# A change to a kernel

A Trainium2 kernel in raw Bass. Each change is traced through the code before it is run; then its result is given, and at the end why.

## The inputs

From the reference program:

~~~python
kernel_name = 'mk_conv_attn_hybrid_d2_conv_nchw256_r2_8558f2'
~~~

The reference program's inputs, by name, type and shape:

~~~text
x: float32 [8, 128, 32, 32]
L0_conv_dw_w: float32 [128, 1, 3, 3]
L0_conv_dw_b: float32 [128]
L0_conv_om_w: float32 [216, 128]
L0_conv_om_b: float32 [216]
L0_conv_vp_w: float32 [128, 128]
L0_conv_vp_b: float32 [128]
L0_conv_op_w: float32 [128, 128]
L1_attn_Wq: float32 [128, 256]
L1_attn_bq: float32 [256]
L1_attn_Wk: float32 [128, 256]
L1_attn_bk: float32 [256]
L1_attn_Wv: float32 [128, 128]
L1_attn_bv: float32 [128]
L1_attn_Wo: float32 [128, 128]
L1_attn_bo: float32 [128]
L1_attn_rel_bias: float32 [8, 65]
L1_attn_ln1_g: float32 [128]
L1_attn_ln1_b: float32 [128]
L1_attn_W_lin: float32 [128, 128]
L1_attn_b_lin: float32 [128]
L1_attn_ln2_g: float32 [128]
L1_attn_ln2_b: float32 [128]
L1_ffn_Wr: float32 [128, 8]
L1_ffn_br: float32 [8]
L1_ffn_ln_g: float32 [8, 128]
L1_ffn_ln_b: float32 [8, 128]
L1_ffn_W1: float32 [8, 128, 512]
L1_ffn_b1: float32 [8, 512]
L1_ffn_W2: float32 [8, 512, 128]
L1_ffn_b2: float32 [8, 128]
~~~

## The kernel

This version passes the check below. Parts that the changes do not touch are left out, as marked.

~~~python
from contextlib import ExitStack
import concourse.bass as bass
from concourse import mybir
ALU = mybir.AluOpType
ACT = mybir.ActivationFunctionType
AX = mybir.AxisListType
F32 = mybir.dt.float32
I32 = mybir.dt.int32
BF16 = mybir.dt.bfloat16
U32 = mybir.dt.uint32
P = 128
IMAGES, SIDE = 8, 32
PIX = SIDE * SIDE
TOK = IMAGES * PIX
CH = 512
HALF = SIDE // 2
NCH = TOK // CH
TPC = CH // P
GROUPS, CG, K = 8, 16, 9
GK = GROUPS * K
WIN5 = 25
# ... lines 22 to 26 left out
UB = 4
# ... lines 28 to 38 left out
def sb(nc, st, name, shape, dt=F32):
    return st.enter_context(nc.sbuf_tensor(name, shape, dt))
def ps(nc, st, name, shape=(P, CH), dt=F32):
    return st.enter_context(nc.psum_tensor(name, list(shape), dt))
def sem(nc, st, name):
    return st.enter_context(nc.semaphore(name))
def front(nc, d, X, VP, OM, flag):
    with ExitStack() as st:
        ident = sb(nc, st, "f_ident", [P, P])
# ... lines 48 to 72 left out
        p_dw = [ps(nc, st, f"f_pdw{h}") for h in range(2)]
        p_stat = p_dw[0]
        p_val = [ps(nc, st, f"f_pval{h}") for h in range(2)]
        p_om = [ps(nc, st, f"f_pom{h}") for h in range(4)]
        x_in = [sem(nc, st, f"x_in{n}") for n in range(IMAGES // 2)]
        w_in = sem(nc, st, "w_in")
        cleared = sem(nc, st, "f_cleared")
# ... lines 80 to 99 left out
        with nc.Block() as block:
            @block.sync
            def _(sp):
                for dst, src in ((ident, "c_ident"), (g4, "c_group4"), (vpT, "vp_wT"), (omT, "om_wT"),
                                 (dww, "dw_w"), (dwb, "dw_b"), (vpb, "vp_b")):
                    sp.dma_start(dst[:], d[src]).then_inc(w_in, 16)
                sp.dma_start(omb[:], d["om_b"].partition_broadcast(P)).then_inc(w_in, 16)
                for n in range(IMAGES):
                    sp.dma_start(X[:, n * PIX:(n + 1) * PIX], d["x"][n]).then_inc(x_in[n // 2], 16)
            @block.gpsimd
            def _(pool):
                for b in xnp:
                    nc.gpsimd.memset(b[:], 0.0).then_inc(cleared, 1)
                nc.gpsimd.memset(eps[:], EPS).then_inc(cleared, 1)
                nc.gpsimd.memset(VP[:], 0.0).then_inc(cleared, 1)
            @block.scalar
            def _(act):
                act.wait_ge(cleared, 4)
# ... lines 118 to 120 left out
                act.wait_ge(w_in, 16 * 8)
# ... lines 122 to 139 left out
            def _(dve):
                dve.wait_ge(w_in, 16 * 8)
                for k in range(PT):
                    dve.tensor_scalar(diag[k][:], ident[:], dww[:, k:k + 1], None, ALU.mult).then_inc(shaped, 1)
                dve.tensor_copy(dwbb[:], dwb[:].to_broadcast([P, P])).then_inc(shaped, 1)
# ... lines 145 to 183 left out
                def offsets(n, j):
                    for q in range(4):
                        dve.wait_ge(om_done, n * 4 + q + 1)
                        dve.tensor_tensor(
                            OM[:, bass.ds(n * 8 + 2 * q, 2), :],
                            p_om[q][:, 0:6 * GK].rearrange("p (t c) -> p t c", t=2),
                            omb[:].rearrange("p (t c) -> p t c", t=1).to_broadcast([P, 2, 3 * GK]),
                            ALU.add).then_inc(om_out, 1)
                    dve.wait_ge(om_out, n * 4 + 4)
                    dve.tensor_reduce(fmax[:, bass.ds(n, 1)], OM[:, bass.ds(n * 8, 8), 0:2 * GK],
                                      AX.XY, ALU.max, apply_absolute_value=True).then_inc(folded, 1)
                def image(n, j):
                    taps(n, j)
                    if not isinstance(n, int) or n:
                        offsets(n - 1, 1 - j)
                images(dve, image)
                offsets(IMAGES - 1, 1)
                dve.wait_ge(folded, 2 * IMAGES + 3)
                dve.tensor_reduce(fone[:], fmax[:], AX.X, ALU.max).then_inc(stat, 1)
                dve.wait_ge(avg, 3)
                dve.tensor_reduce(ftop[:], p_stat[0:1, 0:P], AX.X, ALU.max).then_inc(stat, 1)
                dve.wait_ge(stat, 7)
                dve.tensor_scalar(flag[:], ftop[:], 1.0, None, ALU.is_gt).then_inc(stat, 1)
            @block.tensor
            def _(pe):
                pe.wait_ge(w_in, 16 * 8)
                pe.wait_ge(shaped, PT + 1)
                pe.matmul(p_val[1][:, 0:3 * GK], dwbb[:], omT[:], start=True, stop=True).then_inc(biased, 1)
                pe.wait_ge(stat, 1)
                pe.matmul(p_stat[:, 0:8], g4[:], mv[:, :, 0], start=True, stop=True).then_inc(avg, 1)
                pe.wait_ge(stat, 3)
                pe.matmul(p_stat[:, 8:16], g4[:], var[:], start=True, stop=True).then_inc(avg, 1)
                pe.wait_ge(folded, IMAGES + 3)
                pe.wait_ge(rooted, 1)
                def offsets(n, j):
                    if not isinstance(n, int) or n:
                        pe.wait_ge(om_out, n * 4)
                    for q in range(4):
                        pe.wait_ge(tap_done, n * TD + (TD - 1 + q // 2))
                        for t in range(2):
                            last = pe.matmul(p_om[q][:, t * 3 * GK:(t + 1) * 3 * GK],
                                             omin[j][:, (2 * q + t) * P:(2 * q + t + 1) * P], omT[:],
                                             start=True, stop=True)
                        last.then_inc(om_done, 1)
                def image(n, j):
                    pe.wait_ge(normed, n + 1)
                    if not isinstance(n, int) or n:
                        pe.wait_ge(val_out, n * 2)
                    for h in range(2):
                        pe.matmul(p_val[h][:], vpT[:],
                                  xnp[j][:, 1 + h * HALF:1 + (h + 1) * HALF, 1:1 + SIDE],
                                  start=True, stop=True).then_inc(val_done, 1)
                    for h in range(2):
                        if not isinstance(n, int) or n:
                            pe.wait_ge(tap_done, n * TD - TD + h + 1)
                        for k in range(PT):
                            last = pe.matmul(p_dw[h][:], diag[k][:],
                                             xnp[j][:, k // 3 + h * HALF:k // 3 + (h + 1) * HALF,
                                                    k % 3:k % 3 + SIDE],
                                             start=(k == 0), stop=(k == PT - 1))
                        last.then_inc(dw_done, 1)
                    if not isinstance(n, int) or n:
                        offsets(n - 1, 1 - j)
                images(pe, image)
                offsets(IMAGES - 1, 1)
                pe.wait_ge(stat, 6)
                pe.transpose(p_stat[0:1, 0:P], fone[:], ident[:]).then_inc(avg, 1)
def sample_fast(nc, d, X, VP, OM):
    ROWS = 3 * GROUPS * 5
    pool_taps = (1, 5, 8, 12, 15, 19, 22)
    dve_taps = [t for t in range(WIN5) if t not in pool_taps]
    TAPS = dict(a=dve_taps[1::2], b=dve_taps[0::2], c=pool_taps)
    kind = {t: k for k in TAPS for t in TAPS[k]}
    NA, NBT, NC = (len(TAPS[k]) for k in "abc")
    ND = NA + NBT
    LAGS = dict(a=4, c=7)
    CLOSE, TAKE = 11, 14
    ROUNDS = (8, 12, 16)
    with ExitStack() as st:
        ident = sb(nc, st, "s_ident", [P, P], BF16)
# ... lines 264 to 270 stand in the diff
        parts = sb(nc, st, "s_parts", [P, TPC, 5, 3, GROUPS * 5], BF16)
        AT = [sb(nc, st, f"s_AT{j}", [ROWS, 5, CH], BF16) for j in range(2)]
        prod_a = [sb(nc, st, f"s_pa{i}", [P, CH]) for i in range(3)]
        prod_b = [sb(nc, st, f"s_pb{i}", [P, CH]) for i in range(3)]
# ... lines 275 to 281 stand in the diff
        w_in = sem(nc, st, "s_w_in")
        zeroed = sem(nc, st, "s_zeroed")
        cast = sem(nc, st, "s_cast")
        cleared = sem(nc, st, "s_cleared")
        step = sem(nc, st, "s_step")
        coef = sem(nc, st, "s_coef")
        high = sem(nc, st, "s_high")
        left = sem(nc, st, "s_left")
        mid = sem(nc, st, "s_mid")
        low = sem(nc, st, "s_low")
        turned = sem(nc, st, "s_turned")
        stored = sem(nc, st, "s_stored")
        bc = sem(nc, st, "s_bc")
        mul = sem(nc, st, "s_mul")
        widened = sem(nc, st, "s_widened")
        mul_c = sem(nc, st, "s_mul_c")
        summed = sem(nc, st, "s_summed")
        sum_a = sem(nc, st, "s_sum_a")
        sum_c = sem(nc, st, "s_sum_c")
        outp = sem(nc, st, "s_outp")
        resid = sem(nc, st, "s_resid")
        STEPS = 5
        def known(c):
            return isinstance(c, int)
        def chunks(eng, chunk):
            chunk(0, 0, 0)
            chunk(1, 1, 0)
            with eng.Fori(1, IMAGES - 1) as n:
                chunk(n * 2, 0, n)
                chunk(n * 2 + 1, 1, n)
            chunk(NCH - 2, 0, IMAGES - 1)
            chunk(NCH - 1, 1, IMAGES - 1)
        def window(n, h, t):
            y, x = t // 5, t % 5
            return VP[:, bass.ds(n, 1), h * HALF + y:h * HALF + y + HALF, x:x + SIDE] \
                .rearrange("p o a b -> p (o a) b")
# ... lines 318 to 332 stand in the diff
                            b = TAPS["b"].index(t)
                            pool.wait_ge(mul, c * ND + dve_taps.index(t) + 1)
                            if b == 1:
                                if not known(c) or c >= 2:
                                    pool.wait_ge(outp, c - 1)
                                before = prod_b[0][:]
                            else:
                                pool.wait_ge(summed, c * (NBT - 1) + b - 1)
                                before = acc[j][:]
                            nc.gpsimd.tensor_tensor(acc[j][:], before, prod_b[b % 3][:], ALU.add)\
                              .then_inc(summed, 1)
                        if kind[t] == "c":
                            i = TAPS["c"].index(t)
                            k = (j * NC + i) % 2
                            pool.wait_ge(widened, c * NC + i + 1)
                            if not known(c) or c * NC + i >= 2:
                                pool.wait_ge(sum_c, c * NC + i - 1)
                            nc.gpsimd.tensor_tensor(
                                prod_c[k][:].rearrange("p (a b) -> p a b", a=HALF),
                                wide[k][:].rearrange("p (a b) -> p a b", a=HALF),
                                window(n, j, t), ALU.mult).then_inc(mul_c, 1)
                chunks(pool, chunk)
            @block.scalar
# ... lines 356 to 362 stand in the diff
                   .then_inc(cast, 1)
                def take_high(c):
                    act.wait_ge(coef, c * 9 + 9)
                    if not known(c) or c:
                        act.wait_ge(turned, c * 3)
                    for t in range(TPC):
# ... lines 369 to 380 stand in the diff
                    act.wait_ge(turned, c * 3 + r + 1)
                    q, w = 2 * r, min(2, 5 - 2 * r)
                    act.activation(AT[j][:, q:q + w], p_tr[0:ROWS, 0:w], ACT.Copy).then_inc(stored, 1)
                def chunk(c, j, n):
                    for t in range(WIN5):
                        ahead = not known(c) or c + 1 < NCH
                        if ahead and t == 0:
                            take_high(c + 1)
                        if ahead and t == 5:
                            take_mid(c + 1)
                        if ahead and t in (13, 16, 20):
                            store_rows(c + 1, 1 - j, (13, 16, 20).index(t))
                        if kind[t] == "c":
                            i = TAPS["c"].index(t)
                            act.wait_ge(bc, c * WIN5 + t + 1)
                            if not known(c) or c * NC + i >= 2:
# ... lines 397 to 402 stand in the diff
                    store_rows(0, 0, r)
                chunks(act, chunk)
            @block.vector
            def _(dve):
                flat = "p r t k -> p r (t k)"
                WEIGHT_STEPS = 17
                def weights(c, k):
                    om = OM[:, bass.ds(c * TPC, TPC), :]
                    oy, ox, m = om[:, :, 0:GK], om[:, :, GK:2 * GK], om[:, :, 2 * GK:3 * GK]
                    b = c * STEPS
                    if k == 0:
                        dve.scalar_tensor_tensor(MY[:, 2], oy, 0.0, m, ALU.max, ALU.mult)
                        dve.scalar_tensor_tensor(MY[:, 0], oy, 0.0, m, ALU.min, ALU.mult).then_inc(step, 1)
                    elif k == 1:
                        dve.wait_ge(step, b + 1)
                        dve.tensor_tensor(MY[:, 1], m, MY[:, 2], ALU.subtract).then_inc(step, 1)
                    elif k == 2:
                        dve.wait_ge(step, b + 2)
                        dve.tensor_tensor(MY[:, 1], MY[:, 1], MY[:, 0], ALU.add).then_inc(step, 1)
                    elif k < 6:
                        if k == 3:
                            dve.wait_ge(step, b + 3)
                        for r, q, op in (((0, 2, ALU.max), (1, 2, ALU.max)), ((2, 2, ALU.max), (0, 0, ALU.min)),
                                         ((1, 0, ALU.min), (2, 0, ALU.min)))[k - 3]:
                            ins = dve.scalar_tensor_tensor(PR[:, r, q], ox, 0.0, MY[:, r], op, ALU.mult)
                        if k == 5:
                            ins.then_inc(step, 1)
                    elif k == 6:
                        dve.wait_ge(step, b + 4)
                        dve.tensor_tensor(PR[:, :, 1].rearrange(flat), MY[:].rearrange(flat),
                                          PR[:, :, 2].rearrange(flat), ALU.subtract).then_inc(step, 1)
                    elif k == 7:
                        dve.wait_ge(step, b + 5)
                        dve.tensor_tensor(PR[:, :, 1].rearrange(flat), PR[:, :, 1].rearrange(flat),
                                          PR[:, :, 0].rearrange(flat), ALU.add)
# ... lines 438 to 444 stand in the diff
                        else:
                            dve.wait_ge(cleared, c + 1)
# ... lines 447 to 454 stand in the diff
                                          ALU.subtract).then_inc(left, 1)
                def split_low(c):
                    dve.wait_ge(mid, c + 1)
                    dve.tensor_tensor(parts[:, :, :, 2], rest[:], parts[:, :, :, 1], ALU.subtract)\
                       .then_inc(low, 1)
                def multiply(c, n, h, t):
                    dve.wait_ge(bc, c * WIN5 + t + 1)
                    if kind[t] == "a":
                        a = TAPS["a"].index(t)
                        out = prod_a[a % 3]
                        if not known(c) or c * NA + a >= 3:
                            dve.wait_ge(sum_a, c * NA + a - 2)
                    else:
                        b = TAPS["b"].index(t)
                        out = prod_b[b % 3]
                        if b >= 3:
                            dve.wait_ge(summed, c * (NBT - 1) + max(b - 3, 1))
                        elif not known(c) or c:
                            dve.wait_ge(summed, c * (NBT - 1) + b - 2)
                    dve.tensor_tensor(out[:].rearrange("p (a b) -> p a b", a=HALF),
                                      p_bc[t % NB][:].rearrange("p (a b) -> p a b", a=HALF),
                                      window(n, h, t), ALU.mult).then_inc(mul, 1)
                def residual(c, j):
                    dve.wait_ge(outp, c + 1)
                    cols = X[:, bass.ds(c * CH, CH)]
                    dve.tensor_tensor(cols, cols, p_out[j][:], ALU.add).then_inc(resid, 1)
                def chunk(c, j, n):
                    for t in range(WIN5):
                        if kind[t] != "c":
                            multiply(c, n, j, t)
                        if not known(c) or c + 1 < NCH:
                            if t == 1:
                                split_rest(c + 1)
                            if t == 5:
                                split_low(c + 1)
                        if (not known(c) or c + 2 < NCH) and 5 <= t < 5 + WEIGHT_STEPS:
                            weights(c + 2, t - 5)
                        if t == TAKE and (not known(c) or c):
                            residual(c - 1, 1 - j)
                dve.wait_ge(cast, 2)
                for k in range(WEIGHT_STEPS):
                    weights(0, k)
                split_rest(0)
                split_low(0)
                for k in range(WEIGHT_STEPS):
                    weights(1, k)
                chunks(dve, chunk)
                residual(NCH - 1, 1)
            @block.tensor
            def _(pe):
                pe.wait_ge(cast, 2)
                def turn(c, r):
                    if r == 0:
                        pe.wait_ge(low, c + 1)
                    if not known(c) or c * 3 + r:
                        pe.wait_ge(stored, c * 3 + r)
                    for q in range(2 * r, min(2 * r + 2, 5)):
                        for t in range(TPC):
                            last = pe.transpose(p_tr[0:ROWS, q % 2, t * P:(t + 1) * P],
                                                parts[:, t, q].rearrange("p a b -> p (a b)"), ident[:])
                    last.then_inc(turned, 1)
                def spread(c, j, t):
                    if t % 10 == 0:
                        pe.wait_ge(stored, c * 3 + t // 10 + 1)
                    b = (t - NB) % WIN5
                    back = 0 if t >= NB else 1
                    if not known(c) or c >= back:
                        if kind[b] == "c":
                            pe.wait_ge(widened, c * NC + (TAPS["c"].index(b) + 1 - back * NC))
                        else:
                            pe.wait_ge(mul, c * ND + (dve_taps.index(b) + 1 - back * ND))
                    pe.matmul(p_bc[t % NB][:], sel[:, t % 5, :], AT[j][:, t // 5, :],
                              start=True, stop=True).then_inc(bc, 1)
                def sum_up(c, j, t):
                    if kind[t] == "a":
                        a = TAPS["a"].index(t)
                        pe.wait_ge(mul, c * ND + dve_taps.index(t) + 1)
                        if a == 0 and (not known(c) or c >= 2):
                            pe.wait_ge(resid, c - 1)
                        pe.matmul(p_out[j][:], opT[:], prod_a[a % 3][:], start=(a == 0), stop=False)\
                          .then_inc(sum_a, 1)
                    else:
                        i = TAPS["c"].index(t)
                        pe.wait_ge(mul_c, c * NC + i + 1)
                        pe.matmul(p_out[j][:], opT[:], prod_c[(j * NC + i) % 2][:], start=False, stop=False)\
                          .then_inc(sum_c, 1)
                def close(c, j):
                    pe.wait_ge(summed, c * (NBT - 1) + (NBT - 1))
                    pe.matmul(p_out[j][:], opT[:], acc[j][:], start=False, stop=True).then_inc(outp, 1)
                def sums_due(c, j, t):
                    for k in "ac":
                        b = t - LAGS[k]
                        if b < 0 and kind[b + WIN5] == k and (not known(c) or c):
                            sum_up(c - 1, 1 - j, b + WIN5)
                        if 0 <= b < WIN5 and kind[b] == k:
                            sum_up(c, j, b)
                def chunk(c, j, n):
                    for t in range(WIN5):
                        spread(c, j, t)
                        sums_due(c, j, t)
                        if t in ROUNDS and (not known(c) or c + 1 < NCH):
                            turn(c + 1, ROUNDS.index(t))
                        if t == CLOSE and (not known(c) or c):
                            close(c - 1, 1 - j)
                for r in range(3):
                    turn(0, r)
                chunks(pe, chunk)
                for t in range(max(LAGS.values())):
                    for k in "ac":
                        b = t + WIN5 - LAGS[k]
                        if b < WIN5 and kind[b] == k:
                            sum_up(NCH - 1, 1, b)
                close(NCH - 1, 1)
def sample_general(nc, d, X, VP, OM, flag):
    TPI = PIX // P
    with ExitStack() as st:
        ident = sb(nc, st, "g_ident", [P, P])
        opT = sb(nc, st, "g_opT", [P, P])
        line = sb(nc, st, "g_line", [P, SIDE])
        pix = sb(nc, st, "g_pix", [P, TPI, 2])
        kern = sb(nc, st, "g_kern", [P, 2, GK])
        pos = sb(nc, st, "g_pos", [P, 2, GK])
        W = [sb(nc, st, f"g_W{a}", [P, GK, SIDE]) for a in range(2)]
        outer = sb(nc, st, "g_outer", [P, SIDE, SIDE])
        AG = sb(nc, st, "g_AG", [P, PIX])
        AGT = sb(nc, st, "g_AGT", [P, TPI, P])
        VC = sb(nc, st, "g_VC", [P, PIX])
        VT = sb(nc, st, "g_VT", [P, TPI, P])
        S = sb(nc, st, "g_S", [P, P])
        ST = sb(nc, st, "g_ST", [P, P])
        p_tr = [ps(nc, st, f"g_ptr{i}") for i in range(2)]
        p_s = ps(nc, st, "g_ps", (P, P))
        p_st = ps(nc, st, "g_pst", (P, P))
        p_o = ps(nc, st, "g_po", (P, P))
        w_in = sem(nc, st, "g_w_in")
        image = sem(nc, st, "g_image")
        vturn = sem(nc, st, "g_vturn")
        vout = sem(nc, st, "g_vout")
# ... lines 593 to 605 left out
        with nc.Block() as block:
            @block.sync
            def _(sp):
                far = sp.value_load(flag[0:1, 0:1])
                with sp.If(far > 0):
                    for n in range(IMAGES):
                        sp.dma_start(X[:, n * PIX:(n + 1) * PIX], d["x"][n]).then_inc(w_in, 16)
                    for dst, src in ((ident, "c_ident"), (opT, "op_wT"), (pix, "c_pixel"), (kern, "c_kernel"),
                                     (line, "c_line")):
                        sp.dma_start(dst[:], d[src]).then_inc(w_in, 16)
                sp.nop()
            @block.vector
            def _(dve):
                far = dve.value_load(flag[0:1, 0:1])
                with dve.If(far > 0):
                    dve.wait_ge(w_in, 16 * (IMAGES + 5))
                    with dve.Fori(0, IMAGES) as n:
# ... lines 623 to 626 left out
                        with dve.Fori(0, TPI) as t:
# ... lines 628 to 634 left out
                            for a in range(2):
                                dve.tensor_tensor(
                                    W[a][:], pos[:, a].rearrange("p (k o) -> p k o", o=1)
                                    .to_broadcast([P, GK, SIDE]),
                                    line[:].rearrange("p (o s) -> p o s", o=1).to_broadcast([P, GK, SIDE]),
                                    ALU.subtract).then_inc(dist, 1)
                            dve.wait_ge(tent, c * 2 + 2)
                            dve.tensor_tensor(
                                W[0][:], W[0][:], OM[:, bass.ds(c, 1), 2 * GK:3 * GK]
                                .rearrange("p o k -> p k o").to_broadcast([P, GK, SIDE]),
                                ALU.mult).then_inc(part, 1)
                            with dve.Fori(0, GROUPS) as g:
                                cg = c * GROUPS + g
                                dve.wait_ge(turned, cg * 2)
                                for k in range(K):
                                    wy = W[0][:, bass.ds(g * K + k, 1), :].rearrange("p o s -> p s o")\
                                        .to_broadcast([P, SIDE, SIDE])
                                    wx = W[1][:, bass.ds(g * K + k, 1), :].to_broadcast([P, SIDE, SIDE])
# ... lines 653 to 661 left out
                            dve.wait_ge(applied, c * GROUPS + GROUPS)
# ... lines 663 to 670 left out
            def _(act):
                far = act.value_load(flag[0:1, 0:1])
                with act.If(far > 0):
                    with act.Fori(0, IMAGES) as n:
                        for h in range(2):
                            act.wait_ge(vturn, n + 1)
                            act.activation(VT[:, h * 4:h * 4 + 4].rearrange("p m c -> p (m c)"), p_tr[h][:],
                                           ACT.Copy).then_inc(vout, 1)
                        with act.Fori(0, TPI) as t:
                            c = n * TPI + t
                            for a in range(2):
                                act.wait_ge(dist, c * 2 + a + 1)
                                act.activation(W[a][:], W[a][:], ACT.Abs).then_inc(moved, 1)
                                act.wait_ge(moved, c * (2 + 2 * GROUPS) + a + 1)
                                act.activation(W[a][:], W[a][:], ACT.Relu, bias=1.0, scale=-1.0)\
                                   .then_inc(tent, 1)
                            with act.Fori(0, GROUPS) as g:
                                cg = c * GROUPS + g
                                act.wait_ge(applied, cg)
                                for h in range(2):
                                    act.wait_ge(turned, cg * 2 + h + 1)
                                    act.activation(AGT[:, h * 4:h * 4 + 4].rearrange("p m c -> p (m c)"),
                                                   p_tr[h][:], ACT.Copy).then_inc(moved, 1)
                act.nop()
            @block.tensor
            def _(pe):
                far = pe.value_load(flag[0:1, 0:1])
                with pe.If(far > 0):
                    pe.wait_ge(w_in, 16 * (IMAGES + 5))
                    with pe.Fori(0, IMAGES) as n:
                        pe.wait_ge(image, n + 1)
                        pe.wait_ge(moved, n * (TPI * (2 + 2 * GROUPS)))
                        for m in range(TPI):
                            last = pe.transpose(p_tr[m // 4][:, (m % 4) * P:(m % 4 + 1) * P],
                                                VC[:, m * P:(m + 1) * P], ident[:])
                        last.then_inc(vturn, 1)
                        with pe.Fori(0, TPI) as t:
                            c = n * TPI + t
                            with pe.Fori(0, GROUPS) as g:
                                cg = c * GROUPS + g
# ... lines 711 to 713 left out
                                for m in range(TPI):
                                    last = pe.transpose(p_tr[m // 4][:, (m % 4) * P:(m % 4 + 1) * P],
                                                        AG[:, m * P:(m + 1) * P], ident[:])
                                    if m % 4 == 3:
                                        last.then_inc(turned, 1)
                                pe.wait_ge(moved, c * (2 + 2 * GROUPS) + 2 + 2 * g + 2)
# ... lines 720 to 725 left out
                            pe.transpose(p_st[:], S[:], ident[:]).then_inc(sturn, 1)
# ... lines 727 to 742 left out
class Constants:
    def __init__(self, nc, st):
        self.center = sb(nc, st, "k_center", [P, P])
        self.ones = sb(nc, st, "k_ones", [P, P])
        self.ident = sb(nc, st, "k_ident", [P, P])
        self.eps = sb(nc, st, "k_eps", [P, 1])
def token_norm(nc, d, X, XA, const):
    LAGS = 1
    with ExitStack() as st:
        center, ones, eps = const.center, const.ones, const.eps
        sq = [sb(nc, st, f"n_sq{k}", [P, CH]) for k in range(4)]
        p_c = [ps(nc, st, f"n_pc{k}") for k in range(4)]
        p_v = [ps(nc, st, f"n_pv{k}") for k in range(4)]
        w_in = sem(nc, st, "n_w_in")
        cleared = sem(nc, st, "n_cleared")
# ... lines 758 to 762 left out
        with nc.Block() as block:
            @block.sync
            def _(sp):
                for dst, src in ((center, "c_center"), (ones, "c_ones"), (const.ident, "c_ident")):
                    sp.dma_start(dst[:], d[src]).then_inc(w_in, 16)
            @block.gpsimd
            def _(pool):
                nc.gpsimd.memset(eps[:], EPS).then_inc(cleared, 1)
                nc.gpsimd.memset(XA[:, :, 0:REACH], 0.0).then_inc(cleared, 1)
                nc.gpsimd.memset(XA[:, :, REACH + PIX:], 0.0).then_inc(cleared, 1)
            @block.tensor
            def _(pe):
                pe.wait_ge(w_in, 48)
# ... lines 776 to 787 left out
            def _(act):
                act.preload_act_table_set("natural_log_exp_and_others")
                act.wait_ge(cleared, 3)
# ... lines 791 to 813 left out
def attention(nc, d, XA, const):
# ... lines 815 to 818 left out
    US = NU // NS
    NB = US * UB
    NT = 2 * UB
    ROWS = CH + 2 * REACH
    with ExitStack() as st:
        ident = const.ident
# ... lines 825 to 834 left out
        Q = [sb(nc, st, f"a_Q{j}", [P, 2, NB, 4, QB]) for j in range(2)]
        KT = [sb(nc, st, f"a_KT{j}", [P, 2, PADA]) for j in range(2)]
        V = [sb(nc, st, f"a_V{j}", [QW, NB, HEADS, VW]) for j in range(2)]
# ... lines 838 to 843 left out
        p_s = ps(nc, st, "a_ps", (P, 2, CH))
        p_t = ps(nc, st, "a_pt", (P, 2, NT // 2, P))
        p_m = [ps(nc, st, f"a_pm{k}") for k in range(3)]
        p_o = ps(nc, st, "a_po")
        toeplitz = nc.dram_tensor("toeplitz", [4, QB, 2, QW], F32, kind="Internal").ap()
        w_in = sem(nc, st, "a_w_in")
        rel_in = sem(nc, st, "a_rel_in")
        masked = sem(nc, st, "a_masked")
        cleared = sem(nc, st, "a_cleared")
# ... lines 853 to 918 left out
        with nc.Block() as block:
            @block.sync
            def _(sp):
                for dst, src in ((wq, "wq"), (wk, "wk"), (wv, "wv"), (wo, "wo"), (bq, "bq"),
                                 (bk, "bk"), (bo, "bo")):
                    sp.dma_start(dst[:], d[src]).then_inc(w_in, 16)
                sp.dma_start(bv[:], d["bv"].partition_broadcast(P)).then_inc(w_in, 16)
                sp.wait_ge(masked, 1)
                flat = [[QB * 2 * QW, 4], [2 * QW + 1, QB], [1, 2 * REACH + 1]]
                sp.dma_start(toeplitz.rearrange("r i h w -> (r i) (h w)"),
                             bias[1][:, 0].rearrange("p h w -> p (h w)")).then_inc(rel_in, 16)
                sp.wait_ge(rel_in, 16)
                for hh in range(2):
# ... lines 932 to 934 left out
                    sp.dma_start(dst, src).then_inc(rel_in, 16)
                sp.wait_ge(rel_in, 48)
                for c in range(UB):
                    sp.dma_start(bias[1][:, c].rearrange("p h w -> p (h w)"),
                                 toeplitz.rearrange("r i h w -> (r i) (h w)")).then_inc(rel_in, 16)
            @block.gpsimd
            def _(pool):
                nc.gpsimd.memset(bias[1][:, 0], NEG).then_inc(masked, 1)
                nc.gpsimd.memset(Q[0][:], 0.0).then_inc(cleared, 1)
                for j in range(2):
                    nc.gpsimd.memset(KT[j][:, :, 0:REACH], 0.0).then_inc(cleared, 1)
                    nc.gpsimd.memset(KT[j][:, :, REACH + PIX:], 0.0).then_inc(cleared, 1)
                    nc.gpsimd.memset(V[j][:, :, :, DV:VW], 1.0).then_inc(cleared, 1)
                nc.gpsimd.memset(Q[1][:], 0.0).then_inc(cleared, 1)
# ... lines 949 to 955 left out
            def _(pe):
                pe.wait_ge(w_in, 16 * NW)
                pe.wait_ge(cleared, 8)
# ... lines 959 to 997 left out
                def turn(t, u):
                    for b in range(2):
                        for k in range(NT // 2):
# ... lines 1001 to 1004 left out
                            last = pe.transpose(p_t[0:QW, b, k, :], E[u % 2][:, o, :], ident[:])
# ... lines 1006 to 1020 left out
                def turn_out(t, u):
# ... lines 1022 to 1024 left out
                    pe.transpose(p_o[:, HEADS * VW:HEADS * VW + P], O[u % 2][:], ident[:])\
# ... lines 1026 to 1067 left out
            def _(act):
                act.wait_ge(w_in, 16 * NW)
                act.wait_ge(cleared, 8)
# ... lines 1071 to 1084 left out
                def copy_pt(t, u):
# ... lines 1086 to 1088 left out
                    act.activation(PT[u % 2][:, NT // 2:, :], p_t[0:QW, 1], ACT.Copy).then_inc(pt_act, 1)
                def copy_out(t, place, u):
                    act.wait_ge(oturned, t + 1)
                    act.activation(OT[place % 2][:, u * P:(u + 1) * P],
                                   p_o[:, HEADS * VW:HEADS * VW + P], ACT.Copy).then_inc(ostored, 1)
# ... lines 1094 to 1113 left out
            def _(dve):
                dve.wait_ge(w_in, 16 * NW)
                dve.wait_ge(cleared, 8)
# ... lines 1117 to 1119 left out
                def take(item, number, bank, need, ring, kj, kh, n, h):
# ... lines 1121 to 1126 left out
                    elif kind == "v":
                        dve.tensor_tensor(V[ring][:, m * UB:(m + 1) * UB, :, 0:DV],
                                          p_m[bank][0:QW].rearrange("p (b h w) -> p b h w", b=UB, h=HEADS),
                                          bv[0:QW].rearrange("p (o h w) -> p o h w", o=1, h=HEADS)
                                          .to_broadcast([QW, UB, HEADS, DV]), ALU.add).then_inc(dve_took, 1)
# ... lines 1132 to 1154 left out
                def scale(t, u):
# ... lines 1156 to 1161 left out
                    dve.tensor_tensor(O[u % 2][:].rearrange("p (h w) -> p h w", h=HEADS), po[:, :, 0:DV],
                                      rsum[:, u % 2, :].rearrange("p (h o) -> p h o", o=1)
                                      .to_broadcast([P, HEADS, DV]), ALU.mult).then_inc(scaled, 1)
# ... lines 1165 to 1191 left out
def feed_forward(nc, d, X, XA, const):
    LAGS = 4
    with ExitStack() as st:
# ... lines 1195 to 1204 left out
        p_c1 = [ps(nc, st, f"l_pc1{k}") for k in range(2)]
        p_c2 = [ps(nc, st, f"l_pc2{k}") for k in range(2)]
        p_v1 = ps(nc, st, "l_pv1")
        p_v2 = ps(nc, st, "l_pv2")
        p_l = ps(nc, st, "l_pl")
        w_in = sem(nc, st, "l_w_in")
# ... lines 1211 to 1218 left out
        with nc.Block() as block:
            @block.sync
            def _(sp):
                for dst, src in ((lin, "w_lin"), (vec, "mid_vec")):
                    sp.dma_start(dst[:], d[src]).then_inc(w_in, 16)
            @block.tensor
            def _(pe):
                pe.wait_ge(w_in, 32)
# ... lines 1227 to 1264 left out
            def _(act):
                act.preload_act_table_set("natural_log_exp_and_others")
                act.wait_ge(w_in, 32)
# ... lines 1268 to 1296 left out
            def _(dve):
                dve.wait_ge(w_in, 32)
# ... lines 1299 to 1322 left out
def dispatch(nc, d, X, const, ew, table, slots):
    LAGS = 4
    NT = 2 * TPC
    GRP = NCH // 2
    NR = 21
    with ExitStack() as st:
        center, ones, ident, eps = const.center, const.ones, const.ident, const.eps
# ... lines 1330 to 1354 left out
        both = sb(nc, st, "m_both", [P, NT, EXPERTS])
# ... lines 1356 to 1368 left out
        p_c1 = [ps(nc, st, f"m_pc1{k}") for k in range(2)]
        p_c2 = [ps(nc, st, f"m_pc2{k}") for k in range(2)]
        p_v1 = ps(nc, st, "m_pv1")
        p_v2 = ps(nc, st, "m_pv2")
        p_t = ps(nc, st, "m_pt")
        p_r = ps(nc, st, "m_pr")
        COUNTS = NT * EXPERTS
        w_in = sem(nc, st, "m_w_in")
        cleared = sem(nc, st, "m_cleared")
# ... lines 1378 to 1394 left out
        with nc.Block() as block:
            @block.sync
            def _(sp):
                for dst, src in ((wr, "wr"), (upper, "c_upper"), (full, "c_full"), (num, "c_number"), (region, "c_region"),
                                 (dest, "c_dest"), (pad, "c_pad"), (part, "c_partition"), (blk, "c_block"),
                                 (spare, "c_spare")):
                    sp.dma_start(dst[:], d[src]).then_inc(w_in, 16)
                sp.dma_start(br[:], d["br"].partition_broadcast(P)).then_inc(w_in, 16)
                for dst, src in ((ew.w1, "w1"), (ew.w2, "w2"), (ew.lng, "ln_g"),
                                 (ew.lnb, "ln_b"), (ew.b1, "b1")):
                    sp.dma_start(dst[:], d[src]).then_inc(ew_in, 16)
                sp.dma_start(ew.b2[:].rearrange("p e c -> p (e c)"), d["b2_row"].partition_broadcast(P))\
                  .then_inc(ew_in, 16)
            @block.gpsimd
            def _(pool):
                nc.gpsimd.memset(total[:], 0.0).then_inc(cleared, 1)
                for h in range(2):
                    for c in range(2):
                        nc.gpsimd.memset(pay[c][h][:, :, P:ROW], 0.0).then_inc(cleared, 1)
                tick = sb(nc, st, "m_tick", [1, 2])
                nc.gpsimd.memset(tick[:], 0.0).then_inc(cleared, 1)
                pool.wait_ge(cleared, 6)
# ... lines 1417 to 1431 left out
                pool.wait_ge(w_in, 16 * NW)
# ... lines 1433 to 1439 left out
            def _(pe):
                def step(s, place, h):
                    k = place % 2
                    c = s - 4
                    if within(c):
# ... lines 1445 to 1447 left out
                        for t in range(TPC):
                            last = pe.transpose(p_t[:, t * P:(t + 1) * P], xn[k][:, t * P:(t + 1) * P],
                                                ident[:])
# ... lines 1451 to 1459 left out
                    if within(c):
# ... lines 1461 to 1469 left out
                        if not some(c, 1):
                            pe.wait_ge(w_in, 16 * NW)
                        for t in range(TPC):
                            o = (k * TPC + t) * EXPERTS
# ... lines 1474 to 1504 left out
            def _(act):
                act.preload_act_table_set("natural_log_exp_and_others")
                act.wait_ge(cleared, 6)
# ... lines 1508 to 1517 left out
                def step(s, place, h):
                    k = place % 2
                    c = s - 4
                    if within(c):
# ... lines 1522 to 1527 left out
                        for w in range(2):
                            act.activation(pay[w][place // 2][:, k * TPC:(k + 1) * TPC, 0:P],
                                           p_t[:].rearrange("p (t c) -> p t c", t=TPC), ACT.Copy)\
# ... lines 1531 to 1541 left out
            def _(dve):
                dve.wait_ge(cleared, 6)
# ... lines 1544 to 1547 left out
                def choose(g):
# ... lines 1549 to 1562 left out
                    numb = num[:].rearrange("p (o e) -> p o e", o=1).to_broadcast([P, NT, EXPERTS])
                    for c in range(2):
                        dve.tensor_tensor(hot[:, c], numb, fidx[:, :, c:c + 1].to_broadcast([P, NT, EXPERTS]),
# ... lines 1566 to 1572 left out
                def place_rows(g, h):
# ... lines 1574 to 1591 left out
                    dve.tensor_tensor(at[:], at[:], dst[:, 0:1, :].to_broadcast([P, NT, EXPERTS]), ALU.add)\
# ... lines 1593 to 1611 left out
                def step(s, place, h):
# ... lines 1613 to 1618 left out
                    if within(c):
                        dve.wait_ge(judged, c + 1)
                        if not some(c, 1):
                            dve.wait_ge(w_in, 16 * NW)
                        dve.tensor_tensor(LT[:, k * TPC:(k + 1) * TPC, :],
                                          p_r[:, k * TPC * EXPERTS:(k + 1) * TPC * EXPERTS]
                                          .rearrange(tiles, t=TPC),
                                          br[:].rearrange("p (o e) -> p o e", o=1)
                                          .to_broadcast([P, TPC, EXPERTS]), ALU.add).then_inc(read, 1)
# ... lines 1628 to 1682 left out
def experts(nc, const, ew, table, slots, picks):
    with ExitStack() as st:
        ident, w1, w2, b1, b2 = const.ident, ew.w1, ew.w2, ew.b1, ew.b2
# ... lines 1686 to 1691 left out
        p_x = [ps(nc, st, f"e_px{j}") for j in range(2)]
        p_h = [ps(nc, st, f"e_ph{j}") for j in range(2)]
        p_y = [ps(nc, st, f"e_py{j}") for j in range(2)]
# ... lines 1695 to 1704 left out
        cleared = sem(nc, st, "e_cleared")
        ticked = sem(nc, st, "e_ticked")
        with nc.Block() as block:
            @block.sync
            def _(sp):
                def load(b, j):
                    row = sp.value_load(table[0:1, 0, bass.ds(b, 1)], min_val=0, max_val=SLOTS - P)
                    sp.dma_start(rows[j][:], slots[bass.ds(row, P), :]).then_inc(rows_in[j], 16)
                for b in range(NBX):
                    load(b, b)
                with sp.Fori(1, BLOCKS // NBX) as i:
                    for j in range(NBX):
                        sp.wait_ge(sent[j], i * 16)
                        load(i * NBX + j, j)
            @block.gpsimd
            def _(pool):
                tick = sb(nc, st, "e_tick", [1, 2])
                nc.gpsimd.memset(tick[:], 0.0).then_inc(cleared, 1)
                pool.wait_ge(cleared, 1)
# ... lines 1724 to 1736 left out
            def _(pe):
                def turn_x(b, j, i):
                    pe.wait_ge(rows_in[j], (i + 1) * 16)
                    pe.transpose(p_x[j % 2][:, 0:P], rows[j][:, 0:P], ident[:]).then_inc(x_turned, 1)
# ... lines 1741 to 1771 left out
            def _(act):
                def scale_out(b, j):
                    act.wait_ge(biased, b + 1)
                    act.activation(yw[j][:], yb[j][:], ACT.Copy, scale=rows[j][:, P + 1:P + 2])\
# ... lines 1776 to 1822 left out
def combine(nc, const, ew, X, picks, out):
    NB = 3
    with ExitStack() as st:
        y = [[sb(nc, st, f"c_y{c}{j}", [P, TPC, P]) for j in range(NB)] for c in range(2)]
        o = [sb(nc, st, f"c_o{j}", [P, CH]) for j in range(NB)]
        p_t = [ps(nc, st, f"c_pt{j}") for j in range(NB)]
        y_in, stored, base = ew.loaded[:NB], ew.loaded[NB:2 * NB], 16 * (BLOCKS // NBX)
        both = sem(nc, st, "c_both")
        turned = sem(nc, st, "c_turned")
        added = sem(nc, st, "c_added")
        with nc.Block() as block:
            @block.sync
            def _(sp):
                for c in range(NCH):
                    j = c % NB
                    if c >= NB:
                        sp.wait_ge(turned, c - NB + 1)
                    for k in range(2):
                        src = picks[k * TOK + c * CH:k * TOK + (c + 1) * CH, :]
                        sp.dma_start(y[k][j][:], src.rearrange("(t p) c -> p t c", p=P)).then_inc(y_in[j], 16)
            @block.vector
            def _(dve):
                for c in range(NCH + 1):
                    if c < NCH:
                        j = c % NB
                        dve.wait_ge(y_in[j], base + 32 * (c // NB + 1))
                        dve.tensor_tensor(y[0][j][:], y[0][j][:], y[1][j][:], ALU.add).then_inc(both, 1)
                    if c:
                        b = c - 1
                        dve.wait_ge(turned, b + 1)
                        if b >= NB:
                            dve.wait_ge(stored[b % NB], base + 16 * (b // NB))
                        dve.tensor_tensor(o[b % NB][:], p_t[b % NB][:], X[:, b * CH:(b + 1) * CH], ALU.add)\
                           .then_inc(added, 1)
            @block.tensor
            def _(pe):
                for c in range(NCH):
                    j = c % NB
                    pe.wait_ge(both, c + 1)
                    if c >= NB:
                        pe.wait_ge(added, c - NB + 1)
                    for t in range(TPC):
                        last = pe.transpose(p_t[j][:, t * P:(t + 1) * P], y[0][j][:, t, :], const.ident[:])
                    last.then_inc(turned, 1)
            @block.scalar
            def _(act):
                for c in range(NCH):
                    act.wait_ge(added, c + 1)
                    act.dma_start(out[c // 2, :, (c % 2) * CH:(c % 2 + 1) * CH], o[c % NB][:])\
                       .then_inc(stored[c % NB], 16)
                for j in range(NB):
                    act.wait_ge(stored[j], base + 16 * len(range(j, NCH, NB)))
# ... lines 1875 to 1902 left out
def arrays_of(inp):
# ... lines 1904 to 1909 left out
    om = g("L0_conv_om_w").reshape(GROUPS, 3 * K, P)
    ob = g("L0_conv_om_b").reshape(GROUPS, 3 * K)
# ... lines 1912 to 1917 left out
    n["c_ident"] = np.eye(P, dtype=np.float32)
    n["c_group4"] = np.kron(np.eye(P // 4), np.full((4, 4), 0.25)).astype(np.float32)
    sel = np.zeros((3, GROUPS, 5, 5, P), np.float32)
    for g_ in range(GROUPS):
        for b in range(5):
            sel[:, g_, b, b, g_ * CG:(g_ + 1) * CG] = 1
    n["c_select"] = sel.reshape(3 * GROUPS * 5, 5, P)
# ... lines 1925 to 1946 left out
    n["c_dest"] = (np.arange(TOK, dtype=np.int32).reshape(NCH // 2, 2 * TPC, P).transpose(2, 0, 1)[:, :, None]
# ... lines 1948 to 1957 left out
    point = np.tile(np.arange(K), GROUPS)
# ... lines 1959 to 1973 left out
~~~

## The check

Each version is built for the chip and then run in the instruction-level simulator with its race detector on. The run must end, and the outputs must be finite and agree with the reference within bounds. A version can fail by a data race, a semaphore race, a deadlock, NaN or inf, wrong values, a read of memory that it has not written, or a refusal by the build. The simulator fills memory that was never written with NaN and refuses most reads of bytes that still belong to an earlier tile. The race detector takes semaphore waits and drains, with what follows from them, as order. Queue order serves between TensorE's matmuls and transposes, except in the row-tile case below; on another engine it does not order a compute instruction's write after an earlier compute instruction's read, whatever the distance. It also counts as data races, when nothing orders them, two engines on one PSUM bank and 32-partition quadrant, reads included; two matmuls from different row tiles of one tiling mode into one bank and quadrant; and two Pool instructions in which different Q7 cores both read or both write the same 16 partitions, the cores being counted from each operand's start partition. A wait on an engine's compute instruction covers its earlier compute instructions. Most reads of SBUF or PSUM bytes last written under another tensor's name are refused, padding included.

## Change 1, to the kernel above

~~~diff
--- before.py
+++ after.py
@@ -264,7 +264,6 @@
         sel = sb(nc, st, "s_sel", [ROWS, 5, P], BF16)
         opT = sb(nc, st, "s_opT", [P, P])
         zero = sb(nc, st, "s_zero", [P, 1])
-        A = sb(nc, st, "s_A", [P, TPC, GROUPS, WIN5])
         MY = sb(nc, st, "s_MY", [P, 3, TPC, GK])
         PR = sb(nc, st, "s_PR", [P, 3, 3, TPC, GK])
         rest = sb(nc, st, "s_rest", [P, TPC, 5, GROUPS * 5])
@@ -275,7 +274,9 @@
         prod_c = [sb(nc, st, f"s_pc{i}", [P, CH]) for i in range(2)]
         wide = [sb(nc, st, f"s_wide{i}", [P, CH]) for i in range(2)]
         acc = [sb(nc, st, f"s_acc{j}", [P, CH]) for j in range(2)]
-        NB = 5
+        NB = 3
+        p_A = ps(nc, st, "s_A", (P, 2 * CH))
+        A = p_A[:, 0:TPC * GROUPS * WIN5].rearrange("p (t g w) -> p t g w", t=TPC, g=GROUPS)
         p_bc = [ps(nc, st, f"s_pbc{i}") for i in range(NB)]
         p_out = [ps(nc, st, f"s_pout{j}") for j in range(2)]
         p_tr = ps(nc, st, "s_ptr", (P, 2, CH), BF16)
@@ -318,15 +319,13 @@
         with nc.Block() as block:
             @block.sync
             def _(sp):
-                sp.dma_start(A[:].rearrange("p t g w -> p (t g w)")[:, 0:P], d["c_ident"]).then_inc(w_in, 16)
+                sp.dma_start(prod_a[0][:, 0:P], d["c_ident"]).then_inc(w_in, 16)
                 sp.dma_start(opT[:], d["op_wT"]).then_inc(w_in, 16)
                 sp.dma_start(PR[0:ROWS].rearrange("p a b t k -> p (a b t k)")[:, 0:5 * P],
                              d["c_select"].rearrange("r b c -> r (b c)")).then_inc(w_in, 16)
             @block.gpsimd
             def _(pool):
                 nc.gpsimd.memset(zero[:], 0.0).then_inc(zeroed, 1)
-                pool.wait_ge(cast, 2)
-                nc.gpsimd.memset(A[:], 0.0).then_inc(cleared, 1)
                 def chunk(c, j, n):
                     for t in range(WIN5):
                         if kind[t] == "b" and t != TAPS["b"][0]:
@@ -356,7 +355,7 @@
             def _(act):
                 act.wait_ge(w_in, 48)
                 act.wait_ge(zeroed, 1)
-                act.activation(ident[:], A[:].rearrange("p t g w -> p (t g w)")[:, 0:P], ACT.Copy)\
+                act.activation(ident[:], prod_a[0][:, 0:P], ACT.Copy)\
                    .then_inc(cast, 1)
                 act.activation(sel[:].rearrange("p b c -> p (b c)"),
                                PR[0:ROWS].rearrange("p a b t k -> p (a b t k)")[:, 0:5 * P], ACT.Copy)\
@@ -369,12 +368,14 @@
                         act.activation(parts[:, t, :, 0].rearrange("p q (g b) -> p q g b", b=5),
                                        A[:, t].rearrange("p g (q b) -> p q g b", b=5),
                                        ACT.Copy).then_inc(high, 1)
+                def clear():
+                    act.activation(p_A[:, 0:TPC * GROUPS * WIN5],
+                                   zero[:].to_broadcast([P, TPC * GROUPS * WIN5]), ACT.Copy)\
+                       .then_inc(cleared, 1)
                 def take_mid(c):
                     act.wait_ge(left, c * TPC + TPC)
                     act.activation(parts[:, :, :, 1], rest[:], ACT.Copy).then_inc(mid, 1)
-                    act.activation(A[:].rearrange("p t g w -> p (t g w)"),
-                                   zero[:].to_broadcast([P, TPC * GROUPS * WIN5]), ACT.Copy)\
-                       .then_inc(cleared, 1)
+                    clear()
                 def store_rows(c, j, r):
                     if r == 0 and (not known(c) or c >= 2):
                         act.wait_ge(bc, (c - 1) * WIN5)
@@ -397,6 +398,7 @@
                                 act.wait_ge(mul_c, c * NC + i - 1)
                             act.activation(wide[(j * NC + i) % 2][:], p_bc[t % NB][:], ACT.Copy)\
                                .then_inc(widened, 1)
+                clear()
                 take_high(0)
                 take_mid(0)
                 for r in range(3):
@@ -438,7 +440,7 @@
                     else:
                         i = k - 8
                         q, r = (0, 2, 1)[i // 3], i % 3
-                        v = A[:].rearrange("p t g (a b) -> p (t g) a b", a=5)[:, :, r:r + 3, q:q + 3]
+                        v = A.rearrange("p t g (a b) -> p (t g) a b", a=5)[:, :, r:r + 3, q:q + 3]
                         w = PR[:, r, q].rearrange("p t (g a b) -> p (t g) a b", a=3, b=3)
                         if i:
                             dve.wait_ge(coef, c * 9 + i)
@@ -447,8 +449,8 @@
                         dve.tensor_tensor(v, v, w, ALU.subtract if (r == 0) != (q == 0) else ALU.add)\
                            .then_inc(coef, 1)
                 def split_rest(c):
+                    dve.wait_ge(high, c * TPC + TPC)
                     for t in range(TPC):
-                        dve.wait_ge(high, c * TPC + t + 1)
                         dve.tensor_tensor(rest[:, t].rearrange("p q (g b) -> p q g b", b=5),
                                           A[:, t].rearrange("p g (q b) -> p q g b", b=5),
                                           parts[:, t, :, 0].rearrange("p q (g b) -> p q g b", b=5),
~~~

### Trace

1. The hunks in order:
 - `A` leaves SBUF.
 - `NB` goes 5 to 3. `p_A`, a PSUM tensor of (P, 1024) fp32, is added, with view `A` on its first 800 columns. `p_bc` shrinks to three tensors.
 - The identity DMA lands in `prod_a[0][:, 0:P]`. The Pool wait on `cast` and its memset of `A` go.
 - The ACT identity cast reads `prod_a[0]`.
 - `clear()` is factored out of `take_mid` and called once before `take_high(0)`, incrementing `cleared`.
 - The `weights` view `v` loses `[:]`.
 - `split_rest` waits once on `high` at c*4+4 instead of per t.

2. PSUM space. `p_A` is 4096 bytes per partition, 2 banks. `p_bc` takes 3, `p_out` 2, and `p_tr` (2 x 512 bf16, 2048 bytes) takes 1. The total is exactly 8 banks, so it fits. SBUF only shrinks, by 3200 bytes per partition.

3. Are the new operands legal? The Trainium skill's page "PSUM — Partial Sum Buffer" allows VectorE and ScalarE 4-byte writes and at most one PSUM tensor input per VectorE instruction. `dve.tensor_tensor(v, v, w, ...)` has `v` in PSUM and `w` in `PR`, SBUF. `split_rest` reads `A[:, t]` in PSUM and `parts` in SBUF, and writes `rest` in SBUF. `clear()` writes 800 fp32 to PSUM from `zero` in SBUF. Slice t=2 (columns 400-599) crosses a bank, which concerns an ACT or DVE access and not a matmul output. No Pool instruction touches `p_A` now, since its memset is gone. All legal.

4. Is the staged identity safe in `prod_a[0]`? ACT waits `w_in` 48, all three DMAs, then reads it and increments `cast`. DVE first writes `prod_a[0]` in `multiply`, after `dve.wait_ge(cast, 2)`. That wait covers the identity read. PE reads it later, after `mul`. This closes.

5. Does the count on `cleared` still hold? Formerly Pool gave 1 and `take_mid(c)` gave c+2. Now the early `clear()` gives 1 and `take_mid(0)` gives 2. `weights(0, 8)` waits 1 and `weights(1, 8)` waits 2. The first reaches DVE before `split_rest(0)`, while ACT clears before waiting `coef` 9 in `take_high(0)`, so there is no cycle. The memory is written before DVE reads `v`.

6. Can ACT and DVE meet on the two banks of `p_A`? A chain of order is needed even for reads. DVE read-modify-writes end with `coef` c*9+9, which `take_high(c)` waits for. ACT's four reads end at `high` c*4+4, and `split_rest` now waits for all four before its first read. Under the old per-t wait, DVE would have read slice 0 while ACT read slice 1 in the same bank. The four DVE reads end at `left` c*4+4, waited by `take_mid`, and its `clear()` is waited by the next `weights`. Each handover is closed.

7. The `NB` ring within one chunk. `spread` writes `p_bc[t % NB]` after waiting for tap `b = (t - NB) % WIN5`. In chunk 0, t=3 writes bank 0 and waits for tap 0 (kind b, `mul` 1). t=4 writes bank 1 and waits for tap 1 (kind c, `widened` 1). t=24 writes bank 0 and waits for tap 21. For t from 3 to 24 the tap waited for is the previous user of the same bank, so this is sound.

8. The ring across chunks. Does `(t - NB) % 25` still name the last user of bank `t % NB`? With NB=5, 25 % 5 = 0 and t=0 follows tap 20 in bank 0. With NB=3, 25 % 3 = 1. The last taps of a chunk use these banks: 22 in bank 1, 23 in bank 2, 24 in bank 0. In chunk 1, t=0 writes bank 0 and computes b = 22, kind c, `index(22)` = 6, so it waits `widened` at 7 + (7 - 7) = 7. That is ACT's read of tap 22 from bank 1. Bank 0 still holds tap 24, which this wait does not cover.

9. Is tap 24's read ordered some other way before that matmul? Tap 24 is last in `dve_taps` (18 entries, index 17), kind a. Its read of `p_bc[0]` waits `bc` 25 and yields `mul` 18. PE waits just before chunk 1 t=0 are:
 - `spread(0, 24)` waits `mul` for tap 21, which is 16.
 - `sums_due` at t=24 handles a-tap 20 (kind b, none) and c-tap 17 (none).
 - `stored` at 4 comes from ACT's `store_rows(1, 1, 0)` at its t=13.
 - `widened` 7 is ACT reading tap 22.
None implies `mul` 18. The sum of tap 24 falls at t=3 of chunk 1 (lag 4), later on the PE queue. The suspicion stands: DVE reads bank 0 after `bc` 25 while PE may overwrite it after that same matmul.

10. The other seam slots. t=1 writes bank 1, last used by tap 22, and waits for tap 23 (`mul` 17). That alone says nothing of ACT, but the `widened` 7 wait at t=0 covers it. t=2 writes bank 2, last used by tap 23, and waits for tap 24 (`mul` 18), which covers it. Only t=0 is open, at each of the 15 seams, the Fori trips included.

11. Could a smaller ring deadlock first? DVE tap 10 (a=3) waits `sum_a` 1, given by PE at t=6, while PE needs tap 10 only at t=13. The PE turns at 8, 12 and 16 need ACT's `take_mid` at t=5 and its stores at 13 and 16. ACT reaches those after widening taps already spread. No cycle appears, so the run reaches the first seam.

12. Forecast: the `p_A` move is consistently ordered, but the ring length no longer divides 25. The first fault met should be PE's matmul of chunk 1, tap 0 into `p_bc[0]`, unordered with DVE's read of tap 24 there. It is unordered on every schedule, so the detector should report a data race before any output can be compared.

Verdict before the run: it fails with a data race (chance of passing: 3 in 100).

### Result

The version failed with a data race.

~~~text
PsumBankConflict: PSUM bank conflict (core 0): DVE READ(s_pbc0) and the earlier PE WRITE(s_pbc0) both use PSUM bank 2, partitions 0-31, and nothing orders them: the earlier instruction is PE instruction #210 and engine DVE is only synchronized with PE instructions through #209.
Prior Instruction I-2758 :  PE Matmult wait:S[s_widened]>=7 out=[dt.float32@s_pbc0_set:[[512, 128], [1, 512]]] in=[dt.bfloat16@s_AT1_set:[[2560, 120], [1, 512]], dt.bfloat16@s_sel_set:[[640, 120], [1, 128]]] start_tensor_calc=True stop_tensor_calc=True tile_size=(128, 128) tile_position=(0, 0)  update:S[s_bc]++1
Current Instruction I-1719 : DVE TensorTensor wait:S[s_sum_a]>=6 out=[dt.float32@s_pa2_set:[[512, 128], [1, 512]]] in=[dt.float32@s_pbc0_set:[[512, 128], [1, 512]], dt.float32@VP_set+148:[[10368, 128], [36, 16], [1, 32]]] op=AluOpType.mult  update:S[s_mul]++1
~~~

## Trying a fix

Step 8's fault, confirmed: PE #210, waiting `s_widened` >= 7, writes `s_pbc0` unordered with DVE's tap-24 read, which waits `s_sum_a` >= 6. `spread` must name the bank's true last user: taps 24, 22, 23 for t=0, 1, 2. Changing that one expression keeps three banks.

~~~diff
--- before.py
+++ after.py
@@ -519,5 +519,5 @@
                     if t % 10 == 0:
                         pe.wait_ge(stored, c * 3 + t // 10 + 1)
-                    b = (t - NB) % WIN5
+                    b = t - NB if t >= NB else WIN5 - 1 - (WIN5 - 1 - t) % NB
                     back = 0 if t >= NB else 1
                     if not known(c) or c >= back:
~~~

At each seam t=0 now waits for `mul` at c*18, t=1 for `widened` at c*7 and t=2 for `mul` at c*18-1, so every bank's last read precedes its overwrite. The new wait for tap 24 cannot close a cycle: that product needs only `sum_a` of tap 16, given at PE's t=20. Counts and PSUM space stay. The remaining risk is a later fault in the `p_A` handovers or the shorter ring; their waits look closed. Chance of passing: 90 in 100.

The patched version passed the check.

The run confirms that the one-line patch removes the race, with `p_A` and the three-bank ring kept; the patched version was not run on a chip. It cures the fault and gives up the unsafe overlap of the seam's t=0 matmul with the tap-24 read. "needs only `sum_a` of tap 16" is false: that product also waits for `bc`, and tap 23, ahead of it on DVE, waits for `summed`.

## Why change 1 failed

The deciding rule, in the check's text and in the Trainium skill's PSUM page, is that two engines on one bank and quadrant need order. With `NB = 5`, which divides 25, the look-back named tap 20, the true last user. That page says a chip raises `PSUM_COLLISION` and colliding reads return wrong data. The matmul also overwrites coefficients DVE still needs, so a chip would be harmed whenever the two meet (not run).

The trace in hindsight. The forecast was right. Steps 8 and 9 decided it and hold: the wait at the seam names another bank's user, and no neighbouring PE wait makes up for it. The passing patched version keeps `p_A` and the ring of three, which agrees with steps 2 to 6 on the move and with step 11 on deadlock. That settles nothing about the chip.

To carry over. When the length of a buffer ring changes, recompute by hand, for the first slots after a chunk seam, which use last held the slot. Where the slot is `t % NB` and `t` restarts in each chunk, a modular look-back such as `(t - NB) % WIN5` names the last user of each of those slots only if the ring length divides the period; otherwise another wait must cover that user, as `mul` 18 does at t=2 here.
